# A change to a kernel

A Trainium2 kernel in raw Bass. Each change is traced through the code before it is run; then its result is given, and at the end why.

## The inputs

From the reference program:

~~~python
kernel_name = 'mk_adaln_d2_jaxref_r8_ab4df4'
~~~

The reference program's inputs, by name, type and shape:

~~~text
L0_attn_x: float32 [4, 1024, 128]
L0_attn_Wi: float32 [512, 128]
L0_attn_conv_w: float32 [256, 1, 4]
L0_attn_conv_b: float32 [256]
L0_attn_Wx: float32 [96, 256]
L0_attn_Wdt: float32 [256, 64]
L0_attn_bdt: float32 [256]
L0_attn_A_log: float32 [256, 16]
L0_attn_Dp: float32 [256]
L0_attn_Wo: float32 [128, 256]
L0_ffn_router_w: float32 [8, 128]
L0_ffn_w_gate: float32 [8, 256, 128]
L0_ffn_w_up: float32 [8, 256, 128]
L0_ffn_w_down: float32 [8, 128, 256]
L0_c: float32 [4, 128]
L0_wmod: float32 [128, 768]
L1_attn_W_in: float32 [128, 772]
L1_attn_conv_w: float32 [512, 4]
L1_attn_conv_b: float32 [512]
L1_attn_dt_bias: float32 [4]
L1_attn_A_log: float32 [4]
L1_attn_D: float32 [4]
L1_attn_rms_w: float32 [256]
L1_attn_W_out: float32 [256, 128]
L1_attn_ln_g: float32 [128]
L1_attn_ln_b: float32 [128]
L1_ffn_gate_w: float32 [8, 128]
L1_ffn_gate_b: float32 [8]
L1_ffn_expert_bias: float32 [8]
L1_ffn_w1: float32 [8, 128, 512]
L1_ffn_b1: float32 [8, 512]
L1_ffn_w2: float32 [8, 512, 128]
L1_ffn_b2: float32 [8, 128]
L1_c: float32 [4, 128]
L1_wmod: float32 [128, 768]
~~~

## The kernel

This version passes the check below. Parts that the changes do not touch are left out, as marked.

~~~python
from contextlib import ExitStack
import concourse.bass as bass
from concourse import mybir
ALU = mybir.AluOpType
ACT = mybir.ActivationFunctionType
F32 = mybir.dt.float32
BF16 = mybir.dt.bfloat16
F16 = mybir.dt.float16
AX = mybir.AxisListType.X
P = 128
NBATCH = 4
SEQ = 1024
TOKENS = NBATCH * SEQ
TILES = TOKENS // P
BT = SEQ // P
COL = 512
NCOL = SEQ // COL
TAPS = 4
PAD = TAPS - 1
EPS = 1e-5
JITTER = 0.01
D_IN = 256
HALVES = D_IN // P
N0 = 16
RANK = 64
F0 = 256
NE = 8
D_STATE = 128
HEADS = 4
HD = D_IN // HEADS
F1 = 512
CHOICES = (2, 1)
SLOTS = tuple(c * TILES + NE for c in CHOICES)
ROW_NORMS = ((0, 1), (1, 0), (1, 1))
WIDTH = (3 * F0, 2 * F1 + F1 // P + P)
LATE = (144, 176)
class Memory:
    pass
SORTED_SEMS = ("copied turned turn_read up_done act_done ht_done out_done out_read fetched0 fetched1 fetched2 "
               "fetched3 fetched4 fetched5 fetched6 fetched7 stored0 stored1")
ROUTE_SEMS = "step chosen_done counted marked taken split spot_step"
def mamba(nc, a, m):
    UNITS = 2 * N0
    TOTAL = NBATCH * UNITS
    BS, CS, BUS, HS, DS, XS = 4, 5, 5, 6, 5, 3
    LEAD = 3
    on_pool = lambda g: g % UNITS % 4 == 2
    vector_products = [0]
    pool_products = [0]
# ... lines 50 to 57 stand in the diff
    half_of = lambda g: g % UNITS // N0
    kept_by_pool = lambda g: half_of(g) == 0 and on_pool(g)
    kept_by_act = lambda g: half_of(g) == 0 and not on_pool(g)
    act_kept, pool_kept = [0], [0]
    for g in range(TOTAL):
        act_kept.append(act_kept[-1] + (2 if kept_by_act(g) else 0))
        pool_kept.append(pool_kept[-1] + (1 if kept_by_pool(g) else 0))
# ... lines 65 to 71 stand in the diff
    SCALED = FIRST_MOMENTS + 2
    TAPPED = SCALED + TAPS
    DIAGONAL = TAPPED + HALVES
    OTHER_MOMENTS = DIAGONAL + TILES - BT + 6
    SHIFTED = OTHER_MOMENTS + 1
    MODULATED = SHIFTED + 7
    SILU_C, FIRST_ROOT, DECAY0, OTHER_ROOT, DECAY1 = 1, 3, 4, 6, 7
    def pieces(b, s):
        out = []
        if b == 0:
            if s == FIRST_MOD:
                out += [("columns", 0, 0)]
            if s == FIRST_LOW:
                out += [("low", 0, 1)]
            if FIRST_V <= s < FIRST_V + HALVES:
                out += [("v", 0, HALVES + s - FIRST_V)]
# ... lines 88 to 98 stand in the diff
                out += [("v", b + 1, s - V)]
        if b > 0 and s in TURN:
            out += [("hat", b - 1, TURN.index(s))]
        return out
    early_keys = [("turn", 0, 0), ("x", 0, 0), ("x", 0, 1), ("turn", 0, 1), ("low", 0, 0), ("v", 0, 0), ("v", 0, 1),
                  ("turn", 1, 0), ("turn", 1, 1), ("x", 0, 2), ("x", 0, 3), ("mod", 0, 0), ("mod", 0, 1), ("mod", 0, 2)]
    place, placed = {}, {}
    for key in early_keys:
        place[key] = len(place)
    for b in range(NBATCH):
        for s in range(UNITS):
            placed[b, s] = len(place)
            for key in pieces(b, s):
                place[key] = len(place)
    read = lambda *key: place[key] + 1
    with ExitStack() as ctx:
        sb = lambda name, shape, dt=F32: ctx.enter_context(nc.sbuf_tensor("ma_" + name, shape, dt))
        sem = lambda name: m.kept.enter_context(nc.semaphore("ma_" + name))
        y_ps = ctx.enter_context(nc.psum_tensor("y_ps", [P, HALVES, COL], F32))
        decay = [ctx.enter_context(nc.psum_tensor(f"decay_ps{i}", [P, COL], F32)) for i in range(DS)]
        piece = ctx.enter_context(nc.psum_tensor("piece_ps", [P, COL], F32))
        x_at = [sb(f"xp{i}", [P, HALVES, COL]) for i in range(XS)]
        xp = lambda b, c: x_at[(NCOL * b + c) % XS]
        sz = sb("sz", [P, HALVES, SEQ])
        delta = [sb(f"delta{r}", [P, HALVES, SEQ]) for r in range(2)]
        u = [sb(f"u{r}", [P, HALVES, SEQ]) for r in range(2)]
        low = sb("low", [RANK + 2 * N0, SEQ])
        row_b = [sb(f"row_b{i}", [P, COL]) for i in range(BS)]
        row_c = [sb(f"row_c{i}", [P, COL]) for i in range(CS)]
        bu = [sb(f"bu{i}", [P, HALVES, COL]) for i in range(BUS)]
        h = [sb(f"h{i}", [P, HALVES, COL]) for i in range(HS)]
        carry = sb("carry", [P, HALVES, N0])
        cT, scT = sb("cT", [P, 2, NBATCH]), sb("scT", [P, 2, NBATCH])
        dp0, rms = sb("dp0", [P, HALVES]), sb("rms", [P, HALVES])
        wo = sb("wo", [P, NBATCH, HALVES, P])
        hat = sb("hat", [P, BT, P])
        mean, var, shift = (sb(n, [P, BT]) for n in ("mean", "var", "shift"))
        rows = [nc.dram_tensor(f"bc_rows{b}", (2 * N0, SEQ), F32).ap() for b in range(NBATCH)]
        first_x, mod_loaded, taps_loaded, x_loaded, rest_loaded = (
            sem(n) for n in "first_x mod_loaded taps_loaded x_loaded rest_loaded".split())
        mod_done, prep, act_prep, pool_prep, xn_done, rows_moved = (
            sem(n) for n in "mod_done prep act_prep pool_prep xn_done rows_moved".split())
        (piece_done, piece_read, silu_done, z_silu_done, soft_step, ln_done, delta_done, u_done, stored, bu_done,
         decay_done, scan_done, product_done, pool_product_done, acc_done, yg_done, out_done, x_done, wo_done,
         counted, chain, var_log, rstd_done, shift_done, hat_done, logits_done, logits_read, modulated, act_carry,
         pool_carry) = (
            sem(n) for n in ("piece_done piece_read silu_done z_silu_done soft_step ln_done delta_done u_done stored "
                             "bu_done decay_done scan_done product_done pool_product_done acc_done yg_done out_done "
                             "x_done wo_done counted chain var_log rstd_done shift_done hat_done logits_done "
                             "logits_read modulated act_carry pool_carry").split())
        loaded_b = [sem(f"loaded_b{i}") for i in range(BS)]
        loaded_c = [sem(f"loaded_c{i}") for i in range(CS)]
        block = ctx.enter_context(nc.Block())
        col = lambda c: slice(c * COL, (c + 1) * COL)
        both = lambda row: row[:].unsqueeze(1).broadcast_to([P, HALVES, COL])
        flat = lambda t: t[:].rearrange("p j t -> p (j t)")
        cw0, cw1 = (flat(delta[1])[:, i * TAPS * D_IN:(i + 1) * TAPS * D_IN].rearrange("p (k d) -> p k d", k=TAPS)
                    for i in range(2))
        wmod = [flat(u[1])[:, l * 6 * P:(l + 1) * 6 * P] for l in range(2)]
        win0, wout_raw = (flat(u[1])[:, 12 * P + i * D_IN:12 * P + (i + 1) * D_IN] for i in range(2))
        wout_raw = wout_raw.rearrange("p (j n) -> p j n", j=HALVES)
        modulation = m.gate[0:NBATCH].rearrange("b l g n d -> b (l g n) d")[:, 0:BLOCKS + 2, :]
        by_layer = modulation[:, 0:BLOCKS, :].rearrange("b (l j) d -> b l j d", l=2)
        ln_rows = m.lng_gate[0:NBATCH, 0:2, :]
        size = m.lnb_gate[0:NBATCH].rearrange("b (l g) d -> b l g d", l=2)
        xn = [h[0], h[HS - 1]]
        xn = [t[:].rearrange("p j (t d) -> p (j t) d", d=P) for t in xn]
        mean0, rstd0, tmp0, shift0 = m.weight[:, 0, :], m.weight[:, 1, :], m.mx[0][:, 0, :], m.mx[0][:, 1, :]
        first_banks = {("turn", 0, 0): (y_ps[:, 0, :], None), ("x", 0, 0): (decay[0][:], None),
                       ("x", 0, 1): (decay[1][:], None), ("turn", 0, 1): (decay[2][:], None),
                       ("low", 0, 0): (decay[3][:], None), ("v", 0, 0): (decay[4][:], None),
                       ("v", 0, 1): (piece[:], None), ("turn", 1, 0): (y_ps[:, 0, :], ("turn", 0, 0)),
                       ("turn", 1, 1): (y_ps[:, 1, :], None), ("x", 0, 2): (piece[:], ("v", 0, 1)),
                       ("x", 0, 3): (y_ps[:, 0, :], ("turn", 1, 0)), ("mod", 0, 0): (y_ps[:, 1, :], ("turn", 1, 1)),
                       ("mod", 0, 1): (piece[:], ("x", 0, 2)), ("mod", 0, 2): (y_ps[:, 0, :], ("x", 0, 3))}
        last_use = [("x", 0, 0), ("x", 0, 1), ("turn", 0, 1), ("low", 0, 0), ("v", 0, 0)]
        bank_of = lambda key: first_banks[key][0] if key in first_banks else piece[:]
        @block.sync
        def _(sp):
            def store(b):
                sp.wait_ge(piece_read, read("low", b, NCOL - 1))
                sp.dma_start(rows[b], low[RANK:RANK + 2 * N0, :]).then_inc(stored, 16)
            def store_half(c):
                sp.wait_ge(piece_read, read("low", 0, c))
# ... lines 183 to 201 left out
            def store_rows(b):
                sp.wait_ge(modulated, 2 * b + 2)
                sp.dma_start(m.xs[0][b * SEQ:(b + 1) * SEQ, :].rearrange("(t p) d -> p t d", p=P), hat[:]
# ... lines 205 to 292 left out
        def _(pe):
# ... lines 294 to 298 left out
            def wait_x(b, c):
                if b + c == 0:
                    pe.wait_ge(piece_read, read("x", 0, 1))
                else:
                    pe.wait_ge(silu_done, 2 * b + c)
# ... lines 304 to 309 left out
            def make(key, bank):
# ... lines 311 to 323 left out
                elif kind == "x":
                    j, c = halves[i]
                    pe.wait_ge(piece_read, read("turn", b, c))
# ... lines 327 to 330 left out
                elif kind == "low":
                    wait_x(b, i)
                    for j in range(HALVES):
                        mm = pe.matmul(bank[0:RANK + 2 * N0, :], m.wx[:, j, :], xp(b, i)[:, j, :], start=(j == 0),
                                       stop=(j == 1))
                elif kind == "v":
                    j, c = halves[i]
                    pe.wait_ge(piece_read, read("low", b, c))
                    mm = pe.matmul(bank, m.wdt0[:, j * P:(j + 1) * P], low[0:RANK, col(c)], start=True, stop=True)
                elif kind == "columns":
                    mm = columns(bank, 1)
                elif i == 1:
                    for l in range(2):
                        mm = pe.matmul(bank[0:NBATCH, l * 2 * P:(l + 1) * 2 * P], scT[:, l, :], wmod[l][:, COL:6 * P],
                                       start=True, stop=True)
                else:
                    l = i // 2
                    mm = pe.matmul(bank[0:NBATCH, :], scT[:, l, :], wmod[l][:, 0:COL], start=True, stop=True)
                mm.then_inc(piece_done, 1)
            def skip(b, c):
                if b + c > 0:
                    pe.wait_ge(yg_done, 2 * b + c)
                else:
                    pe.wait_ge(piece_read, read("mod", 0, 2))
                    pe.wait_ge(prep, DIAGONAL)
                wait_x(b, c)
                for j in range(HALVES):
                    pe.matmul(y_ps[:, j, :], m.diagD0[:, j, :], xp(b, c)[:, j, :], start=True, stop=True)
            def add_state(g):
                if g % N0 == 0:
                    skip(g // UNITS, half_of(g))
                for j in range(HALVES):
                    if on_pool(g):
                        pe.wait_ge(pool_product_done, pool_products[g + 1])
                    else:
                        pe.wait_ge(product_done, vector_products[g] + j + 1)
                    mm = pe.matmul(y_ps[:, j, :], m.ident[:], h[g % HS][:, j, :], start=False, stop=True,
                                   skip_group_check=True)
                mm.then_inc(acc_done, 1)
            def project_out(b, c):
                if b + c == 0:
                    pe.wait_ge(wo_done, NBATCH)
                pe.wait_ge(yg_done, 2 * b + c + 1)
                if c == 0:
                    pe.wait_ge(piece_read, placed[b, OUT[0]])
                elif b == 0:
                    pe.wait_ge(piece_read, placed[1, OUT[1]])
                else:
                    pe.wait_ge(logits_read, b)
                for t in range(COL // P):
                    tok = slice(c * COL + t * P, c * COL + (t + 1) * P)
                    for j in range(HALVES):
                        mm = pe.matmul(piece[:, t * P:(t + 1) * P], sz[:, j, tok], wo[:, b, j, :], start=(j == 0),
                                       stop=(j == 1))
                mm.then_inc(out_done, 1)
            def logits(b):
                pe.wait_ge(piece_read, read("hat", b, 1))
                for t in range(BT):
                    mm = pe.matmul(piece[:, t * NE:(t + 1) * NE], m.hT[:, b, PAD + t * P:PAD + (t + 1) * P], m.router[:],
                                   start=True, stop=True)
                mm.then_inc(logits_done, 1)
            pe.wait_ge(prep, CLEARED + 1)
            for _ in range(WARM):
                pe.matmul(piece[:, 0:P], m.ones[:], m.ones[:], start=True, stop=True)
            pe.wait_ge(act_prep, SILU_C)
            pe.wait_ge(mod_loaded, 48)
            columns(y_ps[:, 1, :], 0).then_inc(mod_done, 1)
            for key in early_keys:
                bank, before = first_banks[key]
                if before is not None:
                    pe.wait_ge(piece_read, read(*before))
                if key == ("x", 0, 0):
                    pe.wait_ge(prep, CLEARED)
                    pe.wait_ge(prep, TAPPED)
                if key == ("turn", 1, 1):
                    pe.wait_ge(prep, SCALED)
                if key == ("low", 0, 0):
                    pe.wait_ge(taps_loaded, 16 * 8)
                if key == ("mod", 0, 0):
                    pe.wait_ge(rest_loaded, 16 * 13)
                make(key, bank)
            for b in range(NBATCH):
                for s in range(UNITS):
                    if s == OUT[0]:
                        project_out(b, 0)
                    if b > 0 and s == OUT[1]:
# ... lines 417 to 423 stand in the diff
                        make(key, piece[:])
                    if b > 0 and s == LOGITS:
                        logits(b - 1)
                    if b * UNITS + s >= 2:
                        add_state(b * UNITS + s - 2)
            add_state(TOTAL - 2)
            add_state(TOTAL - 1)
            project_out(NBATCH - 1, 1)
        @block.scalar
        def _(act):
            def soften(b, c):
                r = b % 2
                act.wait_ge(piece_read, read("v", b, 2 * c + 1))
                act.activation(u[r][:, :, col(c)], u[r][:, :, col(c)], ACT.Exp, scale=-1.0).then_inc(soft_step, 1)
            def soften_log(b, c):
                r = b % 2
                act.wait_ge(soft_step, 2 * b + c + 1)
                act.activation(u[r][:, :, col(c)], u[r][:, :, col(c)], ACT.Ln, bias=1.0).then_inc(ln_done, 1)
            def read_piece(key):
                kind, b, i = key
                bank = bank_of(key)
                act.wait_ge(piece_done, place[key] + 1)
                if kind in ("turn", "hat"):
                    sub = int(kind == "hat")
                    ins = act.activation(m.hT[:, b, PAD + i * COL:PAD + (i + 1) * COL], bank, ACT.Identity,
# ... lines 449 to 456 stand in the diff
                    j, c = halves[i]
                    ins = act.activation(sz[:, j, col(c)], bank, ACT.Copy)
                elif kind == "low":
                    if b > 0:
                        act.wait_ge(stored, 16 * (b + 1))
                    ins = act.activation(low[:, col(i)], bank[0:RANK + 2 * N0, :], ACT.Copy)
                elif kind == "v":
                    j, c = halves[i]
                    r = b % 2
                    if b == 1:
                        act.wait_ge(pool_prep, 10)
                    if b > 1:
                        act.wait_ge(bu_done, (b - 1) * UNITS)
                    act.activation(delta[r][:, j, col(c)], bank, ACT.Relu, bias=m.bdt0[:, j:j + 1])
                    ins = act.activation(u[r][:, j, col(c)], bank, ACT.Abs, bias=m.bdt0[:, j:j + 1])
                elif kind == "columns":
                    columns = bank[:, 0:4 * NBATCH].rearrange("p (g j b) -> p g j b", g=2, j=2)
                    act.activation(m.shift[:, 1], columns[:, :, 0, :], ACT.Copy)
                    ins = act.activation(m.scale[:, 1], columns[:, :, 1, :], ACT.Identity, bias=1.0)
                elif i == 1:
                    two = bank[0:NBATCH, :].rearrange("b (l n d) -> b l n d", l=2, n=2)
                    act.activation(modulation[:, 4:6, :], two[:, 0], ACT.Copy)
                    ins = act.activation(modulation[:, 10:12, :], two[:, 1], ACT.Copy)
                else:
                    l = i // 2
                    ins = act.activation(modulation[:, 6 * l:6 * l + 4, :],
                                         bank[0:NBATCH, :].rearrange("b (n d) -> b n d", n=4), ACT.Copy)
                ins.then_inc(piece_read, 1)
            def state_decay(g, j):
                b, c, n = g // UNITS, half_of(g), g % N0
                s = 2 * g + j
                if n == 0 and j == 0:
                    act.wait_ge(delta_done, 2 * b + c + 1)
                if s == 0:
                    act.wait_ge(pool_prep, 1)
                if s < DS:
                    act.wait_ge(piece_read, read(*last_use[s]))
                else:
                    before, side = (s - DS) // 2, (s - DS) % 2
                    if on_pool(before):
                        act.wait_ge(scan_done, s - DS + 1)
                    else:
                        act.wait_ge(product_done, vector_products[before] + side + 1)
                    if kept_by_act(before):
                        act.activation(carry[:, side, before % N0:before % N0 + 1], decay[s % DS][:, COL - 1:COL], ACT.Copy
                                       ).then_inc(act_carry, 1)
                        act.wait_ge(act_carry, act_kept[before] + side + 1)
                act.activation(decay[s % DS][:], delta[b % 2][:, j, col(c)], ACT.Exp, scale=m.negA0[:, j, n:n + 1]
                               ).then_inc(decay_done, 1)
            def root(b):
                act.wait_ge(chain, CHAIN * (b + 1))
                act.activation(var[:], var[:], ACT.Ln).then_inc(var_log, 1)
                act.wait_ge(var_log, b + 1)
                act.activation(var[:], var[:], ACT.Exp, scale=-0.5).then_inc(rstd_done, 1)
            def make_hat(b, t):
                if t == 0:
                    act.wait_ge(shift_done, b + 1)
                    if b > 0:
                        act.wait_ge(m.rows_stored, 16 * b)
                    else:
                        act.wait_ge(piece_done, read("turn", 3, 1))
                act.activation(hat[:, t, :], m.X[:, b * BT + t, :], ACT.Identity, bias=shift[:, t:t + 1],
                               scale=var[:, t:t + 1]).then_inc(hat_done, 1)
            def make_first_hat(b, t):
                if t == 0:
                    act.wait_ge(prep, SHIFTED)
                    if b == 3:
                        act.wait_ge(piece_done, read("turn", 2, 1))
                tile = b * BT + t
                act.activation(hat[:, t, :], m.X[:, tile, :], ACT.Identity, bias=shift0[:, tile:tile + 1],
                               scale=rstd0[:, tile:tile + 1]).then_inc(hat_done, 1)
            def first_root(i, tiles):
                act.wait_ge(prep, (FIRST_MOMENTS, OTHER_MOMENTS)[i])
                act.activation(rstd0[:, tiles], rstd0[:, tiles], ACT.Ln).then_inc(act_prep, 1)
                act.wait_ge(act_prep, (FIRST_ROOT, OTHER_ROOT)[i] - 1)
                act.activation(rstd0[:, tiles], rstd0[:, tiles], ACT.Exp, scale=-0.5).then_inc(act_prep, 1)
            act.wait_ge(mod_loaded, 48)
            act.activation(scT[:], cT[:], ACT.Silu).then_inc(act_prep, 1)
            act.preload_act_table_set("natural_log_exp_and_others")
            first_root(0, slice(0, BT))
            act.preload_act_table(ACT.Silu)
            act.wait_ge(prep, SCALED)
            for key in early_keys[:4]:
                if key == ("x", 0, 0):
                    act.wait_ge(taps_loaded, 16 * 8)
                read_piece(key)
            act.preload_act_table_set("natural_log_exp_and_others")
            read_piece(("low", 0, 0))
            act.activation(m.negA0[:], m.negA0[:], ACT.Exp).then_inc(act_prep, 1)
            first_root(1, slice(BT, TILES))
            for key in early_keys[5:7]:
                read_piece(key)
            soften(0, 0)
            soften_log(0, 0)
            for key in early_keys[7:9]:
                read_piece(key)
            for j in range(HALVES):
                state_decay(0, j)
            read_piece(("x", 0, 2))
            for j in range(HALVES):
                state_decay(1, j)
            for key in early_keys[10:]:
                read_piece(key)
            act.wait_ge(piece_read, read("x", 0, 3))
            xs = xp(0, 1)
            act.activation(xs[:], xs[:], ACT.Silu).then_inc(silu_done, 1)
            act.preload_act_table_set("natural_log_exp_and_others")
            for b in range(NBATCH):
                more = b + 1 < NBATCH
                for s in range(UNITS):
# ... lines 567 to 575 stand in the diff
                        make_hat(b - 1, 2 * (s - HAT))
                        make_hat(b - 1, 2 * (s - HAT) + 1)
                    for n in FIRST_HAT:
                        if b == 0 and FIRST_HAT[n] <= s < FIRST_HAT[n] + BT // 2:
                            make_first_hat(n, 2 * (s - FIRST_HAT[n]))
# ... lines 581 to 592 stand in the diff
                            act.activation(z, z, ACT.Silu).then_inc(z_silu_done, 1)
                        act.preload_act_table_set("natural_log_exp_and_others")
                    if b == 0 and s == ROWS:
                        act.wait_ge(rest_loaded, 16 * 13)
                        act.activation(m.negA1[:], m.negA1[:], ACT.Exp).then_inc(act_prep, 1)
                    if b == 0 and s == FIRST_SOFT:
                        soften(0, 1)
                    if b == 0 and s == FIRST_SOFT + 1:
                        soften_log(0, 1)
                    if more and s == SOFT:
                        for c in range(NCOL):
                            soften(b + 1, c)
                    if more and SOFT < s <= SOFT + 2:
                        soften_log(b + 1, s - SOFT - 1)
        @block.gpsimd
        def _(pool):
            def make_u(b, c):
                r = b % 2
                pool.wait_ge(delta_done, 2 * b + c + 1)
                pool.tensor_tensor(u[r][:, :, col(c)], delta[r][:, :, col(c)], xp(b, c)[:], ALU.mult).then_inc(u_done, 1)
            def make_bu(g):
                b, c = g // UNITS, half_of(g)
                pool.wait_ge(loaded_b[g % BS], 16 * (g // BS + 1))
                pool.wait_ge(u_done, 2 * b + c + 1)
                if g >= BUS:
                    pool.wait_ge(scan_done, 2 * (g - BUS) + 2)
                pool.tensor_tensor(bu[g % BUS][:], u[b % 2][:, :, col(c)], both(row_b[g % BS]), ALU.mult).then_inc(bu_done, 1)
            def times_c(g):
                n = g % N0
                pool.wait_ge(loaded_c[g % CS], 16 * (g // CS + 1))
                pool.wait_ge(scan_done, 2 * g + 2)
                hs = h[g % HS]
                if kept_by_pool(g):
                    pool.tensor_copy(carry[:, :, n:n + 1], hs[:, :, COL - 1:COL]).then_inc(pool_carry, 1)
                    pool.wait_ge(pool_carry, pool_kept[g + 1])
                pool.tensor_tensor(hs[:], hs[:], both(row_c[g % CS]), ALU.mult).then_inc(pool_product_done, 1)
            def moments(b):
                tiles = slice(b * BT, (b + 1) * BT)
                even, odd = m.stats[:, tiles, 1], m.stats[:, tiles, 4]
                pool.wait_ge(counted, BT * (b + 1))
                if b > 0:
                    pool.wait_ge(hat_done, BT * (b + 2))
                before = CHAIN * b
                pool.tensor_tensor(shift[:], even, odd, ALU.subtract).then_inc(chain, 1)
                pool.tensor_tensor(mean[:], even, odd, ALU.add).then_inc(chain, 1)
                pool.tensor_tensor(var[:], m.stats[:, tiles, 2], m.stats[:, tiles, 5], ALU.add).then_inc(chain, 1)
                pool.wait_ge(chain, before + 3)
                pool.tensor_scalar(mean[:], mean[:], -0.5, None, ALU.mult).then_inc(chain, 1)
                pool.tensor_tensor(shift[:], shift[:], shift[:], ALU.mult).then_inc(chain, 1)
                pool.tensor_scalar(var[:], var[:], 4.0 / P, None, ALU.mult).then_inc(chain, 1)
                pool.wait_ge(chain, before + 6)
                pool.tensor_tensor(var[:], var[:], shift[:], ALU.add).then_inc(chain, 1)
                pool.wait_ge(chain, before + 7)
                pool.tensor_scalar(var[:], var[:], 0.25, EPS, ALU.mult, ALU.add).then_inc(chain, 1)
            def make_shift(b):
                pool.wait_ge(rstd_done, b + 1)
                pool.tensor_tensor(shift[:], mean[:], var[:], ALU.mult).then_inc(shift_done, 1)
            def modulate(b, i):
                row, op = ((m.scale_row, ALU.mult), (m.shift_row, ALU.add))[i]
                if i == 0:
                    pool.wait_ge(piece_done, read("hat", b, 1))
                else:
                    pool.wait_ge(modulated, 2 * b + 1)
                pool.tensor_tensor(hat[:], hat[:], row[:, 0, b, :].unsqueeze(1).broadcast_to([P, BT, P]), op
                                   ).then_inc(modulated, 1)
            def prepare_layer1(i):
                if i == 0:
                    pool.wait_ge(rest_loaded, 16 * 13)
                if i < TAPS:
                    pool.tensor_tensor(m.wc1[:, i, :], m.win1[:, 0:D_IN], cw1[:, i, :], ALU.mult).then_inc(pool_prep, 1)
                elif i < TAPS + HALVES:
                    j = i - TAPS
                    pool.tensor_scalar(m.wout1[:, j, :], wout_raw[:, j, :], rms[:, j:j + 1], None, ALU.mult
                                       ).then_inc(pool_prep, 1)
                else:
                    pool.tensor_scalar(m.count128[:], m.count[:, 0:TILES], float(P), None, ALU.mult).then_inc(pool_prep, 1)
                    pool.tensor_tensor(m.gb1[:, 0, :], m.gb1[:, 0, :], m.gb1[:, 1, :], ALU.add).then_inc(pool_prep, 1)
                    pool.wait_ge(act_prep, DECAY1)
                    pool.tensor_scalar(m.negA1[:], m.negA1[:], -1.0, None, ALU.mult).then_inc(pool_prep, 1)
            pool.wait_ge(act_prep, DECAY0)
# ... lines 673 to 675 left out
            for g in range(TOTAL):
# ... lines 677 to 681 left out
                if b + 1 < NBATCH and U <= s < U + 2:
                    make_u(b + 1, s - U)
# ... lines 684 to 697 left out
        def _(dve):
# ... lines 699 to 716 left out
            def times_c(g, j):
# ... lines 718 to 721 left out
                elif g in (0, HS - 1):
                    dve.wait_ge(piece_done, read("turn", min(g, 1), 1))
# ... lines 724 to 734 left out
            def add_out(b, q):
                dve.wait_ge(out_done, 2 * b + q + 1)
                xs = m.X[:, b * BT + 4 * q:b * BT + 4 * q + 4, :]
                dve.tensor_tensor(xs, xs, piece[:].rearrange("p (t d) -> p t d", t=4), ALU.add).then_inc(x_done, 1)
# ... lines 739 to 768 left out
            def modulate_rows(i):
                gates = by_layer[:, :, 2:6:3, :]
                settle()
                if i == 0:
                    dve.wait_ge(piece_read, read("mod", 0, 2))
# ... lines 774 to 819 left out
            dve.tensor_tensor(u[0][:, :, col(0)], delta[0][:, :, col(0)], xp(0, 0)[:], ALU.mult).then_inc(u_done, 1)
            for b in range(NBATCH):
                more = b + 1 < NBATCH
                for s in range(UNITS):
# ... lines 824 to 830 left out
                    for c in range(NCOL):
                        of = b - c
                        if of >= 0:
                            if s == GATE[c]:
                                gate(of, c)
                            if s == OUT[c] + 1:
                                add_out(of, c)
                            if COUNT[c] <= s < COUNT[c] + COL // P:
                                count(of * BT + c * (COL // P) + s - COUNT[c])
# ... lines 840 to 847 left out
                    if more and SUM <= s < SUM + 2:
                        make_delta(b + 1, s - SUM)
# ... lines 850 to 855 left out
def route(nc, a, m, layer):
# ... lines 857 to 865 left out
    with ExitStack() as ctx:
# ... lines 867 to 906 left out
        def _(pe):
# ... lines 908 to 923 left out
            for k in range(choices):
                for t in range(TILES):
                    if t % MARK == 0:
                        g = (k * TILES + t) // MARK
                        pe.wait_ge(marked, marks + own_marks(g + 1))
                        if g in by_act:
                            pe.wait_ge(spot_step, act_marks + 2 * by_act.index(g) + 2)
# ... lines 931 to 1058 left out
        def _(sp):
            if layer == 0:
# ... lines 1061 to 1066 left out
                sp.dma_start(m.xs[0][LAST * SEQ:, :].rearrange("(t p) d -> p t d", p=P), hat[:]).then_inc(m.rows_stored, 16)
# ... lines 1068 to 1073 left out
def sorted_experts(nc, m, layer):
# ... lines 1075 to 1078 left out
    GROUP, READ = 4, 8
    ROWS, WS, HS = 8, 7, 3
    tag = f"s{layer}_"
    with ExitStack() as ctx:
# ... lines 1083 to 1099 left out
        def _(pool):
            pool.wait_ge(m.rows_stored, 16 * NBATCH * (layer + 1))
            for s in range(slots):
                if s >= ROWS:
                    pool.wait_ge(turned, base + s - ROWS + 1)
                pool.indirect_dma_start(rows[s % ROWS][:], None, m.xs[layer], bass.IndirectOffsetOnAxis(
# ... lines 1106 to 1138 left out
        def _(act):
# ... lines 1140 to 1144 left out
            def activate(s):
                act.wait_ge(up_done, base + s + 1)
                if layer == 0:
                    if s >= 2:
                        act.wait_ge(ht_done, base + s - 1)
                    act.activation(act_g[s % 2][:], up_ps[s % 2][:, 0:F0], ACT.Silu).then_inc(act_done, 1)
# ... lines 1151 to 1216 left out
        fetched, before = m.rows_fetched, m.fetches
# ... lines 1218 to 1244 left out
def middle(nc, m):
# ... lines 1246 to 1250 left out
    SILU = 6
    CS = 3
    valid = lambda b: 0 <= b < NBATCH
    def pieces(b, s):
        n = b + 1
        out = []
        if s == 0 and valid(b - 2):
            out += [("n11", b - 2, 0), ("n11", b - 2, 1)]
        if s == 5 and valid(b + 2):
            out += [("n10", b + 2, 0), ("n10", b + 2, 1)]
        if s >= 6 and valid(b + 2):
            out += [("raw", b + 2, 2, s - 6), ("raw", b + 2, 3, s - 6)]
        if valid(n):
            if s < 4:
                out += [("x", n, s // 2, s % 2)]
            elif s < 6:
                out += [("z", n, s - 4, 0), ("z", n, s - 4, 1)]
        return out
    place = {}
    for b in ROUNDS:
        for s in range(BT):
            for key in pieces(b, s):
                place[key] = len(place)
    read = lambda *key: place[key] + 1
# ... lines 1275 to 1277 left out
    with ExitStack() as ctx:
# ... lines 1279 to 1296 left out
        xdt, xdd, S = (two(n, [P, HEADS, HD]) for n in ("xdt", "xdd", "S"))
# ... lines 1298 to 1312 left out
        names = ("piece_done piece_read silu_done conv_step combined small hats_done n10_var n10_rstd n10_xn "
# ... lines 1314 to 1318 left out
        (piece_done, piece_read, silu_done, conv_step, combined, small, hats_done, n10_var, n10_rstd, n10_xn,
# ... lines 1320 to 1339 left out
        def _(sp):
# ... lines 1341 to 1355 left out
            def store_normed(n):
                sp.wait_ge(modulated11, 2 * n + 2)
                sp.dma_start(m.xs[1][n * SEQ:(n + 1) * SEQ, :].rearrange("(t p) d -> p t d", p=P),
# ... lines 1359 to 1369 left out
        def _(pool):
# ... lines 1371 to 1377 left out
            def modulate(n, sub, i, turned, done):
                row, op = ((m.scale_row, ALU.mult), (m.shift_row, ALU.add))[i]
                which = ROW_NORMS.index((1, sub))
# ... lines 1381 to 1402 left out
            for b in ROUNDS:
                sent = 0
                for s in range(BT):
# ... lines 1406 to 1414 left out
                    if s == 7 and valid(b + 2):
                        modulate(b + 2, 0, 0, read("n10", b + 2, 1), modulated10)
                    if s == 0 and valid(b + 1):
                        modulate(b + 1, 0, 1, read("n10", b + 1, 1), modulated10)
                    if s == 3 and valid(b):
                        add_bias(b)
                    if s in (1, 2) and valid(b - 2):
                        modulate(b - 2, 1, s - 1, read("n11", b - 2, 1), modulated11)
        @block.tensor
        def _(pe):
            def piece(key):
                i = place[key]
                bank = pre[i % 2]
                wait(pe, piece_read, i - 1)
# ... lines 1429 to 1434 left out
                else:
                    j, c = key[2:]
                    pe.wait_ge(piece_read, read("n10", n, 1))
# ... lines 1438 to 1444 left out
            def time_steps(n):
                pe.wait_ge(piece_read, read("n10", n, 1))
# ... lines 1447 to 1457 left out
            def logits(n):
                pe.wait_ge(piece_read, read("n11", n, 1))
# ... lines 1460 to 1463 left out
            def overlap(T):
                b = T // BT
                pe.wait_ge(silu_done, SILU * b + 2)
                pe.matmul(g_ps, xbc[b % 2][2][:, tok(T)], xbc[b % 2][3][:, tok(T)], start=True, stop=True
                          ).then_inc(g_done, 1)
            def turn(T):
                b, t = divmod(T, BT)
                pe.wait_ge(silu_done, SILU * b + 4)
# ... lines 1472 to 1523 left out
            for b in ROUNDS:
                for s in range(BT):
# ... lines 1526 to 1543 left out
                    for key in pieces(b, s):
# ... lines 1545 to 1548 left out
        def _(act):
            def read_piece(key):
                i = place[key]
                bank = pre[i % 2]
                kind, n = key[:2]
                act.wait_ge(piece_done, i + 1)
                if kind in ("n10", "n11"):
                    sub, r = int(kind == "n11"), key[2]
                    ins = act.activation(m.hT[:, n, PAD + r * COL:PAD + (r + 1) * COL], bank[:], ACT.Identity,
                                         bias=m.shift[:, 1, sub, n:n + 1], scale=m.scale[:, 1, sub, n:n + 1])
                else:
                    j, c = key[2:]
                    if kind == "raw":
                        wait(act, conv_step, n * 2 * TAPS)
                    dst = (raw[j - 2][:, PAD + c * COL:PAD + (c + 1) * COL] if kind == "raw" else
                           xbc[n % 2][j][:, col(c)] if kind == "x" else sz[n % 2][:, j, col(c)])
                    ins = act.activation(dst, bank[:], ACT.Copy)
                ins.then_inc(piece_read, 1)
# ... lines 1567 to 1587 left out
            def enter(n):
                act.wait_ge(piece_read, read("x", n, 1, 1))
                act.wait_ge(conv_step, (n + 1) * 2 * TAPS)
                for j in (2, 3, 0, 1):
                    xs = xbc[n % 2][j]
                    act.activation(xs[:], xs[:], ACT.Silu, bias=m.cb1[:, j:j + 1]).then_inc(silu_done, 1)
                act.preload_act_table_set("natural_log_exp_and_others")
            def gate(n):
                act.wait_ge(piece_read, read("z", n, 1, 1))
                for j in range(HALVES):
                    z = sz[n % 2][:, j, :]
                    act.activation(z, z, ACT.Silu).then_inc(silu_done, 1)
                act.preload_act_table_set("natural_log_exp_and_others")
# ... lines 1601 to 1627 left out
            act.preload_act_table_set("natural_log_exp_and_others")
# ... lines 1629 to 1631 left out
            for b in ROUNDS:
                for s in range(BT):
# ... lines 1634 to 1641 left out
                    for key in pieces(b, s):
                        read_piece(key)
# ... lines 1644 to 1665 left out
        def _(dve):
# ... lines 1667 to 1708 left out
            def convolve(n, k):
                for q, j in enumerate(CONV):
                    src, dst, tap = raw[q][:, k:k + SEQ], xbc[n % 2][j], m.tap1[:, j, k:k + 1]
                    if k == 0:
                        dve.wait_ge(piece_read, read("raw", n, j, 1))
# ... lines 1714 to 1769 left out
            def gate(T):
# ... lines 1771 to 1776 left out
                dve.wait_ge(silu_done, SILU * b + 6)
# ... lines 1778 to 1886 left out
def build(nc, a, out):
    with ExitStack() as ctx:
# ... lines 1889 to 1931 left out
        m.xs = [nc.dram_tensor(f"xs{layer}", (TOKENS, P), F32).ap() for layer in range(2)]
# ... lines 1933 to 2024 left out
~~~

## The check

Each version is built for the chip and then run in the instruction-level simulator with its race detector on. The run must end, and the outputs must be finite and agree with the reference within bounds. A version can fail by a data race, a semaphore race, a deadlock, NaN or inf, wrong values, a read of memory that it has not written, or a refusal by the build. The simulator fills memory that was never written with NaN and refuses most reads of bytes that still belong to an earlier tile. The race detector takes semaphore waits and drains, with what follows from them, as order. Queue order serves between TensorE's matmuls and transposes, except in the row-tile case below; on another engine it does not order a compute instruction's write after an earlier compute instruction's read, whatever the distance. It also counts as data races, when nothing orders them, two engines on one PSUM bank and 32-partition quadrant, reads included; two matmuls from different row tiles of one tiling mode into one bank and quadrant; and two Pool instructions in which different Q7 cores both read or both write the same 16 partitions, the cores being counted from each operand's start partition. A wait on an engine's compute instruction covers its earlier compute instructions. Most reads of SBUF or PSUM bytes last written under another tensor's name are refused, padding included.

## Change 1, to the kernel above

~~~diff
--- before.py
+++ after.py
@@ -50,8 +50,9 @@
     for g in range(TOTAL):
         vector_products.append(vector_products[-1] + (0 if on_pool(g) else 2))
         pool_products.append(pool_products[-1] + (1 if on_pool(g) else 0))
-    Z, XP, SILU, LOW, V, SOFT, SUM, U = 4, 8, 13, 15, 17, 22, 24, 26
-    GATE, OUT, COUNT = (17, 1), (22, 2), (24, 5)
+    Z, XP = (5, 6, 8, 11), (4, 7, 10, 13)
+    Z_SILU, X_SILU, LOW, V, SOFT, SUM, U = 12, 14, 16, 18, 23, 25, 27
+    GATE, OUT, COUNT = (18, 2), (22, 3), (24, 5)
     MOMENTS, ROOT, SHIFT, HAT, TURN, LOGITS, MODULATE = 14, 15, 16, 25, (27, 29), 31, 30
     CHAIN = 8
     halves = [(j, c) for c in range(NCOL) for j in range(HALVES)]
@@ -65,7 +66,7 @@
     FIRST_LOW, FIRST_V, FIRST_SOFT, FIRST_SUM, FIRST_U = 1, 2, 5, 7, 8
     WARM = 14
     FIRST_HAT = {2: 9, 3: 17}
-    FIRST_TURN = {2: 13, 3: 24}
+    FIRST_TURN = {2: 14, 3: 24}
     ROWS, STORE_ROWS, LOAD_ROWS, WEIGH_OUT, FIRST_MOD, LAYER1 = 3, 11, 13, 18, 12, 4
     BLOCKS = 12
     CLEARED, FIRST_MOMENTS = 1, 2 + BT + 6
@@ -88,11 +89,11 @@
             for n in FIRST_TURN:
                 if FIRST_TURN[n] <= s < FIRST_TURN[n] + 2:
                     out += [("turn", n, s - FIRST_TURN[n])]
-        if Z <= s < Z + 4:
-            out += [("z", b, s - Z)]
+        if s in Z:
+            out += [("z", b, Z.index(s))]
         if b + 1 < NBATCH:
-            if XP <= s < XP + 4:
-                out += [("x", b + 1, s - XP)]
+            if s in XP:
+                out += [("x", b + 1, XP.index(s))]
             if LOW <= s < LOW + 2:
                 out += [("low", b + 1, s - LOW)]
             if V <= s < V + 4:
@@ -417,7 +418,7 @@
                         project_out(b - 1, 1)
                     for key in pieces(b, s):
                         pe.wait_ge(piece_read, place[key])
-                        if s == Z and b > 0:
+                        if s == Z[0] and b > 0:
                             pe.wait_ge(x_done, 2 * (b - 1) + 2)
                         if s in (FIRST_TURN[3], TURN[0]):
                             pe.wait_ge(x_done, 2 * b + 1)
@@ -449,8 +450,8 @@
                                          bias=m.shift[:, 0, sub, b:b + 1], scale=m.scale[:, 0, sub, b:b + 1])
                 elif kind == "x":
                     j, c = halves[i]
-                    if b > 0:
-                        act.wait_ge(u_done, 2 * (b - 1) + 2)
+                    if 2 * b + c >= XS:
+                        act.wait_ge(u_done, 2 * b + c - XS + 1)
                     ins = act.activation(xp(b, c)[:, j, :], bank, ACT.Identity if b + c > 0 else ACT.Silu,
                                          bias=m.cb0[:, j:j + 1])
                 elif kind == "z":
@@ -567,9 +568,6 @@
                     g = b * UNITS + s
                     if 1 < g + 1 < TOTAL:
                         state_decay(g + 1, 0)
-                    if s > 0:
-                        for key in pieces(b, s - 1):
-                            read_piece(key)
                     if b > 0 and s == ROOT:
                         root(b - 1)
                     if b > 0 and HAT <= s < HAT + BT // 2:
@@ -581,12 +579,16 @@
                             make_first_hat(n, 2 * (s - FIRST_HAT[n]) + 1)
                     if 1 < g + 1 < TOTAL:
                         state_decay(g + 1, 1)
-                    if s == SILU:
-                        if more:
-                            act.wait_ge(piece_read, read("x", b + 1, 3))
-                            for c in range(NCOL):
-                                xs = xp(b + 1, c)
-                                act.activation(xs[:], xs[:], ACT.Silu).then_inc(silu_done, 1)
+                    if s > 0:
+                        for key in pieces(b, s - 1):
+                            read_piece(key)
+                    if more and s == X_SILU:
+                        act.wait_ge(piece_read, read("x", b + 1, 3))
+                        for c in range(NCOL):
+                            xs = xp(b + 1, c)
+                            act.activation(xs[:], xs[:], ACT.Silu).then_inc(silu_done, 1)
+                        act.preload_act_table_set("natural_log_exp_and_others")
+                    if s == Z_SILU:
                         act.wait_ge(piece_read, read("z", b, 3))
                         for c in range(NCOL):
                             z = sz[:, :, col(c)]
~~~

### Trace

1. The hunks in order.
 - Schedule constants: Z and XP become tuples (5, 6, 8, 11) and (4, 7, 10, 13). SILU splits into Z_SILU 12 and X_SILU 14. LOW, V, SOFT, SUM, U, GATE and OUT each move one later, and COUNT stays (24, 5).
 - FIRST_TURN[2] goes from 13 to 14.
 - `pieces` uses `s in Z` and `s in XP`, which alters the numbers in `place` and `placed` and the use of the single PSUM bank `piece`.
 - PE: the `x_done` guard moves from `s == Z` to `s == Z[0]`.
 - ACT: the `u_done` wait for x pieces is keyed by the XS = 3 slots of `x_at`.
 - ACT: the `read_piece` loop moves from between the two `state_decay` calls to after the second.
 - ACT: one SILU block becomes an X block at s = 14 and a Z block at s = 12, with one more table preload.

2. Order of pieces in one batch. For b = 1 the sequence is x0 at 4, z0 at 5, z1 at 6, x1 at 7, z2 at 8, x2 at 10, z3 at 11, x3 at 13, low at 16 and 17, v at 18 to 21, hat at 27 and 29. PE and ACT both build from `pieces`, so `place` numbers agree on both sides. ACT reads the pieces of step s-1 at step s. No piece falls at s = 31, so `if s > 0` drops none.

3. Do the silu blocks come after their reads? z3 is made at 11 and read at ACT step 12, where Z_SILU follows `read_piece`. x3 is made at 13 and read at 14, ahead of X_SILU. The waits `read("x", b + 1, 3)` and `read("z", b, 3)` are met by earlier reads on the same queue, so no self-wait arises. Low at 16 waits `silu_done`, which comes from step 14. V ends at 21 and is read at 22, and `soften` is at 23. `soften_log` runs at 24 and 25, `make_delta` at 25 and 26. The decay of the next batch waits for `delta_done` at step 31. No cycle appears.

4. Does the late `read_piece` hang ACT? `state_decay(g+1, 1)` has s' = 2g+3 and before = (2g-2)//2 = g-1, side 0. It waits on DVE's product or scan of g-1, which rests on `decay_done`, `loaded_c`, `bu_done`, `acc_done` and, in the second half, the carries. Within a batch none of these needs the piece delayed by that one call. That closes on the printed lines.

5. Is the looser `u_done` wait sufficient for the x slots? Index k = 2b+c, slot k % 3, former occupant k-3, whose u is count k-2 = k-XS+1.
 - k = 2 takes a fresh slot 2.
 - k = 3 reuses slot 0 and waits for 1, the u of (0, 0). The other reader, `skip(0, 0)`, is issued on PE at s = 2, ahead of x piece 2 at s = 10. ACT waits for `piece_done` of that piece, and a wait on a compute instruction covers the engine's earlier compute instructions.
 - k = 4 reuses slot 1 and waits for 2; `skip(0, 1)` came at s = 18 of b = 0, before x0 of batch 2.
 - k = 7 waits for 5, the u of (2, 0).
The slots hold.

6. `sz`: z0 is written by ACT after its `piece_done`, and PE issued `project_out(b - 1, 1)`, the last reader of `sz`, at s = 3, before z0 at 5. Covered likewise.

7. Gate and skip: `gate(b-1, 1)` at DVE step 2 feeds `skip(b, 0)` at PE step 2 through `yg_done` 2b. `gate(b, 0)` at 18 pairs with `skip(b, 1)`, issued at s = 18 for g = 16. The project at 3 comes after the gate at 2. These agree.

8. The bank `piece` around project_out. `project_out(b - 1, 1)` runs at PE step OUT[1] = 3 and writes all four 128-column blocks of `piece`. Its reader is DVE's `add_out` at step OUT[1]+1 = 4: `dve.tensor_tensor(xs, xs, piece[:]...).then_inc(x_done, 1)`. The next overwrite of `piece` must therefore wait for `x_done` = 2(b-1)+2. The only printed place for that is `if s == Z[0] and b > 0:`, s = 5.
 Which piece comes first after step 3? For b = 1 it is ("x", 2, 0) at s = XP[0] = 4, one step before the guarded step. In the earlier numbering the project was at 2 and Z = 4 was the first piece, with x only from 8, so the guard sat on the first writer.

9. Does another wait cover x0 at s = 4? Take b = 1.
 - `pe.wait_ge(piece_read, place[key])` counts only ACT's reads of earlier pieces. `add_out` raises `x_done`, not `piece_read`, so it is met by reads from batch 0.
 - `s in (FIRST_TURN[3], TURN[0])` means 24 or 27.
 - `make` for kind x waits `piece_read` for ("turn", 2, 0), made at step 14 of batch 0. Lines 327 to 330, the rest of this branch, are left out.
 - `add_state` at s = 3 is for g = 33 and waits `product_done`. `state_decay(36, 0)` has s' = 72, before = 33, side 1, so it waits for that last product; hence the product precedes scan 36 on DVE. `add_out(0, 1)` waits only for `out_done` and is placed at DVE step 4, and its `x_done` is not what this wait sees. The product of g = 33 does not follow `add_out` unless DVE's omitted lines lag oddly.
 - `add_state(34)` is issued after x0, so it cannot help.
So PE can write `piece` with the x matmuls while DVE reads the projection, or before that read.

10. The extent: all 128 partitions and the whole bank on both sides. The Trainium skill's PSUM page says two engines on one bank and quadrant at once collide and are not arbitrated, so order must come from a semaphore. Queue order on PE orders x0 only after the project's matmuls, not after DVE's read. For b = 2 the same occurs. For b = 3 no x piece exists, z0 at 5 is first and the guard works; for b = 0 no project precedes.

11. Other guards on `piece`. After OUT[0] = 22 the first piece is turn 3 at 24 for b = 0 and hat at 27 for b > 0, both guarded by `x_done` 2b+1. V ends at 21, and `project_out(b, 0)` waits `placed[b, 22]`. These hold. FIRST_TURN[2] = 14 falls after `make_first_hat` ends at 12, and the hat of batch 3 starts at 17 behind `read("turn", 2, 1)`, turn 2 ending at 15.

12. Weighing. No deadlock was found, and the slot waits hold. The fault is the unguarded overwrite of `piece` by ("x", b+1, 0) at s = 4 for b = 1 and 2, against `add_out`'s read. The missing order exists on every schedule, so the race detector should report it at b = 1, before any output can be compared. Wrong values in X would be a later effect. The forecast is a data race on the PSUM bank, with the remaining doubt in the unprinted lines of `make` and the DVE loop.

Verdict before the run: it fails with a data race (chance of passing: 6 in 100).

### Result

The version failed with a data race.

~~~text
PsumBankConflict: PSUM bank conflict (core 0): DVE READ(piece_ps) and the earlier PE WRITE(piece_ps) both use PSUM bank 7, partitions 0-31, and nothing orders them: the earlier instruction is PE instruction #204 and engine DVE is only synchronized with PE instructions through #198.
Prior Instruction I-1099 :  PE Matmult out=[dt.float32@piece_ps_set:[[512, 128], [1, 512]]] in=[dt.float32@hT_set+2057:[[4108, 128], [1, 512]], dt.float32@wc0_set+768:[[1024, 128], [1, 128]]] start_tensor_calc=False stop_tensor_calc=True tile_size=(128, 128) tile_position=(0, 0)  update:S[ma_piece_done]++1
Current Instruction I-4122 : DVE TensorTensor wait:S[ma_out_done]>=2 out=[dt.float32@X_set+512:[[4096, 128], [1, 512]]] in=[dt.float32@X_set+512:[[4096, 128], [1, 512]], dt.float32@piece_ps_set:[[512, 128], [1, 512]]] op=AluOpType.add  update:S[ma_x_done]++1
~~~

## Trying a fix

Step 9 found it. I-1099 reads `hT` at 2057 = 2 * 1027 + 3, so it is ("x", 2, 0); I-4122 is `add_out(0, 1)`, with `ma_out_done` at 2. The `x_done` guard must stand at XP[0] = 4, and at Z[0] = 5 for batch 3.

~~~diff
--- before.py
+++ after.py
@@ -419,5 +419,5 @@
                     for key in pieces(b, s):
                         pe.wait_ge(piece_read, place[key])
-                        if s == Z[0] and b > 0:
+                        if s in (XP[0], Z[0]) and b > 0:
                             pe.wait_ge(x_done, 2 * (b - 1) + 2)
                         if s in (FIRST_TURN[3], TURN[0]):
~~~

In batches 1 and 2 the x piece at step 4 now waits for the projection's reader; batch 3 keeps its wait at step 5, and a repeated wait is harmless. The new risk is a cycle: `add_out` at DVE step 4 must not need `add_state` of step 2, issued on PE after the wait. A product there needs slots freed six states earlier, so a cycle is unlikely. A hidden fault in unprinted DVE lines is the remaining doubt. Chance of passing: 86 in 100.

The patched version passed the check.

The run confirms that the wait at `XP[0]` closes the race and that no second fault shows in the check; the patched version was not run on a chip. The patch cures the fault and keeps the new schedule. For b = 1 and 2 the wait at `Z[0]` is a harmless repeat. The forecast's product that "needs slots freed six states earlier" rests on DVE lines left out, though `HS` is 6.

## Why change 1 failed

The deciding rule is that of the check, which wants the accesses of two engines to one PSUM bank and quadrant ordered. The data of this kernel also need the bank's next writer to come after its last reader. In the passing kernel the guard stood at Z = 4, the first piece after the projection, with x only from 8. So `x_done` came before every later write of `piece`.

The PSUM page adds that engines on one bank and quadrant collide unarbitrated, so on a chip accesses that overlap in time would raise an error and mostly give the reader wrong data, and an early overwrite alone loses the projection (not run).

The trace in hindsight. Steps 8 and 9 decided it: they named the bank, the reader, the first writer at s = 4 and the guard one step late.

Step 1 is false in "GATE and OUT each move one later": OUT goes from (22, 2) to (22, 3), so its first entry stays 22. Later steps use 22, so nothing followed from the slip.

Step 4 claims too much in "closes on the printed lines": the waits of DVE's scan stand in lines left out. The patched version keeps that move of `read_piece` and passed.

Step 5 calls `skip(0, 0)` "the other reader" of the slot, but the `low` matmuls read `xp` too. PE issues them before that `skip`, so the same wait covers them and the result of the step stands.

Step 9 guessed at DVE's omitted lines ("lag oddly") and lacked lines 327 to 330. The message settles both for this pair: DVE was synchronized only through #198, and the write was not held.

The trace named no second fault, and none showed. Its claim about b = 2 was not run by itself.

To carry over. When a change reorders the pieces that share one PSUM bank, find which piece now follows each other user of the bank and check that this piece is ordered after that user's reader, by a wait before it or by what follows from other waits, in every batch including the last.
